# A change to a kernel

A Trainium2 kernel in raw Bass. Each change is traced through the code before it is run; then its result is given, and at the end why.

## The kernel

This version passes the check below. Parts that the changes do not touch are left out, as marked.

~~~python
import math
from contextlib import ExitStack
import numpy as np
import concourse.bass as bass
from concourse import mybir
F32 = mybir.dt.float32
F32R = mybir.dt.float32r
BF16 = mybir.dt.bfloat16
I32 = mybir.dt.int32
I16 = mybir.dt.int16
ALU = mybir.AluOpType
ACT = mybir.ActivationFunctionType
AX = mybir.AxisListType
P = 128
N = 3125
E = 50000
# ... lines 17 to 20 left out
NT = -(-N // P)
# ... lines 22 to 36 left out
EC = 12
EG = EC * P
NG = -(-E // EG)
LASTE = E - (NG - 1) * EG
REST, PART = divmod(LASTE, P)
CHUNKS = [EC] * (NG - 1) + [-(-LASTE // P)]
TSHIFT = P.bit_length() - 1
PAD_DST = -1000000
SLOTS = 5
ROUNDS = 3 * -(-NT // 2)
EXPS = ROW
ROWC = 384
XT = 8
MIX0 = 2
CUT = 18
LEAD = 2
AHEAD = 6
# ... lines 54 to 59 stand in the diff
BLOCKS = 7
BLOCK_TILES = [NT // BLOCKS + (i < NT % BLOCKS) for i in range(BLOCKS)]
FIRST_TILE = [sum(BLOCK_TILES[:b]) for b in range(BLOCKS)]
STEPS = [(e, i) for i in range(BLOCKS) for e in range(2)] + [(e, i) for e in range(2, NX) for i in range(BLOCKS)]
RAMP = 2 * BLOCKS
SHARE = RAMP + 1
FIRST_STEP = {e: STEPS.index((e, 0)) for e in range(NX)}
LAST_STEP = {e: STEPS.index((e, BLOCKS - 1)) for e in range(NX)}
SPLIT = {FIRST_STEP[e] - 2 + m: (e, m) for e in range(2, NX) for m in range(3)}
HALVES = [[(t, min(2, FIRST_TILE[b] + BLOCK_TILES[b] - t)) for t in range(FIRST_TILE[b], FIRST_TILE[b] + BLOCK_TILES[b], 2)]
          for b in range(BLOCKS)]
NA = 16
PAIRS = [range(t, min(t + 2, NT)) for t in range(0, NT, 2)]
PIECES = HALVES[0] + list(zip(FIRST_TILE[1:], BLOCK_TILES[1:]))
STRIP = 32
# ... lines 75 to 81 left out
    return slice(start, start + size) if isinstance(start, int) else bass.ds(start, size)
def need(eng, sem, count):
    if count > 0:
        eng.wait_ge(sem, count)
class Chain:
    def __init__(self, eng, sem):
        self.eng, self.sem, self.n = eng, sem, 0
    def link(self, ins):
        ins.then_inc(self.sem, 1)
        self.n += 1
        self.eng.wait_ge(self.sem, self.n)
def program(nc, a, out):
    with ExitStack() as ctx:
        def sb(name, shape, dt=F32):
            return ctx.enter_context(nc.sbuf_tensor(name, shape, dt))
# ... lines 97 to 104 stand in the diff
        b_seg = bank[6:8]
        with ExitStack() as late:
            def late_sb(name, columns_, dt=F32R):
                return late.enter_context(nc.sbuf_tensor(name, [P, columns_], dt))
            late_sb("under_rows", KC * NPAD, F32)
            even = [late_sb(f"even{i}", KC * MAXB) for i in range(2)]
            late_sb("under_rows_8", 8 * ROW - 2 * KC * MAXB, F32)
            g3_all = late_sb("gates3", NT * STRIP, F32)
            gT3 = late_sb("gatesT", TURNS * P)
            bo_split = late_sb("bo_split", F)[:, :]
            late_sb("under_sums", (NT + 1 - 8) * ROW - NT * STRIP - TURNS * P - F, F32)
            frh_all = late_sb("frh", KC * NPAD)
            frl_all = late_sb("frl", KC * NPAD)
            ew_all = late_sb("ew", 2 * 2 * 3 * KC * F)
            late_sb("under_slots", (SLOTS + 1) * EC * ROW - 2 * KC * NPAD - 2 * 2 * 3 * KC * F, F32)
# ... lines 120 to 145 left out
        ohT = [sb(f"ohT{i}", [P, EG], BF16) for i in range(2)]
        dstb = [sb(f"dstb{i}", [P, EG], I16) for i in range(2)]
        U = sb("U", [P, 2, 3, OC])
# ... lines 149 to 156 left out
        ident = ip[:, 0, :]
# ... lines 158 to 162 left out
        ones = sb("ones", [P, P])
        avg = sb("avg", [P, P])
        col_i = sb("col_i", [P, 1], I32)
        col_f = sb("col_f", [P, 1])
        src_l = sb("src_l", [P, NG, EC], I32)
# ... lines 168 to 170 left out
        rng_i = sb("rng_i", [NG, 6], I32)
        tab = sb("tab", [1, NG, 2], I32)
        first_f = sb("first_f", [P, NG])
        firstm = sb("firstm", [P, NG])
# ... lines 175 to 204 left out
        wr = sb("wr", [P, KC, NX])
        wr2 = sb("wr2", [P, KC, 2 * NX], F32R)
        brb = sb("brb", [P, NX])
        low = sb("low", [P, 1])
        low_i = sb("low_i", [P, 1], I32)
        keep = sb("keep", [P, 1])
        gred = sb("gred", [P, 4])
        fvec = sb("fvec", [P, 10, KC * NX])
        ftmp = sb("ftmp", [P, 2, KC * NX])
        faff = sb("faff", [P, 4, KC * NX])
        gate = sb("gate", [P, NT, NX])
        winv = sb("winv", [P, NT, H])
        uflat = U[:, :, :, :].rearrange("p a m n -> p (a m n)")
        early = uflat.bitcast(I32)
        dst_rows = early[0:NG, 0:EG]
# ... lines 220 to 227 stand in the diff
        ohf = [oh[i][:, :, :].rearrange("p c w -> p (c w)") for i in range(2)]
        wx = ohf[0][:, 0:KC * HW].rearrange("p (k n) -> p k n", k=KC)
        hbias = ohf[0][:, KC * HW:(KC + 1) * HW]
        wT = ohf[1][:, 0:KC * F].rearrange("p (c n) -> p c n", c=KC)
        bcolb = ohf[1][:, KC * F:KC * F + 256].rearrange("p (c m) -> p c m", c=KC)
        row_f = ohf[1][:, 1024:1024 + P]
        wpw = oT[:, 0:MC * 32].rearrange("p (c o) -> p c o", c=MC)
        S = ohf[1][:, 0:2 * XP].rearrange("p (k n) -> p k n", k=KC)
        kbuf = [U[:, i, 0, :] for i in range(2)]
        vbuf = [U[:, i, 1, :] for i in range(2)]
        qbuf = [U[:, i, 2, :] for i in range(2)]
        nspill = exr[:, :, :].rearrange("p t h -> p (t h)").bitcast(BF16)
        spill = [junk[:, :].bitcast(BF16)[:, i * 512:(i + 1) * 512] for i in range(2)]
        wrh, wrl = wr2[:, :, 0:NX], wr2[:, :, NX:2 * NX]
        bo_raw, bo_hi = wres[:, 0, :], wres[:, 1, :]
        names = ("rstd f0 inv_f0 n2 n t0 t1 t2 fsq no2 rs nf2 ff scale nb").split()
        nd = {k: nodes[:, i, :] for i, k in enumerate(names)}
        s = {}
# ... lines 246 to 252 stand in the diff
            "z_mm z_evac u_mm u_evac fsq_ready qk_ready eps_ready",
            "o_ready o_tr oT_ready r_mm mixed_ready no2_ready",
            "dstb_free win_tmp win_ready hte_ready z_part z_done zl_ready exp_done msg_ready",
            "seg_ready acc_done g_free xoT xhte xoh xseg",
            "ft_ready nf2_ready th_in th_out m_ready faff_in faff_out wr_hi wr_lo",
            "mx_tr mx_red mx_mm winv_ready weighed rstd_in rstd_out xs2_in xs2_ready tr2_done",
            "frh_ready frl_ready lg_mm sm_in sm_out gates g3_hi g3_in gt_tr gt_ready bo_clear bo_in bo_mm x2b ff_ready scaled rows_added",
            "w_hi w_lo h1_mm h1_r h1_hi h1_lo h2_mm h2_r h2_hi h2_lo y_mm y_add y_tile out_done out_act",
        ):
            s.update({k: sem(k) for k in names_.split()})
        x_part = [sem(f"x_part{i}") for i in range((NT - 1) // XT)]
        gath = [sem(f"gath{i}") for i in range(SLOTS)]
        dstl = [sem(f"dstl{i}") for i in range(2)]
        dstf = [sem(f"dstf{i}") for i in range(2)]
        x_back = [sem(f"x_back{i}") for i in range(2)]
# ... lines 268 to 277 left out
            pair, part = divmod(r, 3)
            start = 2 * pair * P
            return pair, range(2 * part, 2 * part + 2), start, min(2 * P, NPAD - start)
        def tiles_of(b):
            return range(FIRST_TILE[b], FIRST_TILE[b] + BLOCK_TILES[b])
        def outputs_of(b):
            for j in range(-(-columns(b) // P)):
                size = min(P, columns(b) - j * P)
                yield j, slice(j * P, j * P + size), bank[4 + j // 2][0:size, (j % 2) * F:(j % 2 + 1) * F]
        def store(eng, t, lo, hi, signal):
            eng.dma_start(out[t * P + lo:t * P + hi, :].rearrange("n (c f) -> n c f", c=KC), mixed[lo:hi, t]).then_inc(s[signal], 16)
        def turn_bank(n):
            return bank[n % 2] if n < NT else bank[6 + (n - NT) % 2]
        def project_bank(t):
            return bank[2 + t % AHEAD]
# ... lines 293 to 308 stand in the diff
                sp.dma_start(buf[0:PART, NG - 1, REST:REST + 1], a[flat][whole + REST * P:E][:, None]).then_inc(s["edges"], 16)
            for dst, src in (
                (wqkv, a["wqkv"].rearrange("(k p) n -> p k n", p=P)),
                (wpw, a["wpw"]), (mixvec[:, :, :], a["mixvec"]),
                (wres[:, :, :], a["wres"].rearrange("(c p) n -> p c n", p=P)),
                (bres[:, :], a["b_res"][None, :].broadcast_to([P, F])),
            ):
                sp.dma_start(dst, src).then_inc(s["w_mix"], 16)
            for dst, src in ((fvec[:, :, :], a["fvec"]), (wr[:, :, :], a["Wr"].rearrange("(k p) e -> p k e", p=P)),
                             (brb[:, :], a["br"][None, :].broadcast_to([P, NX]))):
                sp.dma_start(dst, src).then_inc(s["w_ffn"], 16)
            def targets(g):
# ... lines 321 to 329 stand in the diff
                    sp.dma_start(raw[e % 2][:, m], src).then_inc(w_raw[e % 2], 16)
            def rows_back(b):
                first_ = FIRST_TILE[b]
                whole_ = min(BLOCK_TILES[b], NT - 1 - first_)
                src = a["x"][first_ * P:(first_ + whole_) * P, :].rearrange("(t p) f -> p t f", p=P)
                sp.dma_start(xst[b % 2][:, 0:whole_, :], src).then_inc(x_back[b % 2], 16)
                if whole_ < BLOCK_TILES[b]:
                    sp.dma_start(xst[b % 2][0:LASTN, whole_, :], a["x"][(NT - 1) * P:N, :]).then_inc(x_back[b % 2], 16)
            for g in range(2, NG):
                if g == NT + MIX0 + 4:
                    sp.wait_ge(s["o_tr"], NT)
                    sp.wait_ge(s["no2_ready"], NT)
                    rows_back(0)
                    rows_back(1)
                targets(g)
                if g == NT + MIX0 + 4:
                    sp.wait_ge(s["u_mm"], 3 * NT)
                    sp.wait_ge(s["z_mm"], ROUNDS)
                    weights(0)
                    weights(1)
            sp.wait_ge(s["bo_clear"], 1)
            for q in range(STRIPS):
                for part in range(3):
                    row = q * STRIP + part * NX
                    sp.dma_start(bo_raw[row:row + NX, :], a["bo"]).then_inc(s["bo_in"], 16)
            for b in range(2, BLOCKS):
                sp.wait_ge(s["rows_added"], b - 1)
                rows_back(b)
            for e in range(2, NX):
                sp.wait_ge(s["w_hi"], 3 * (e - 1))
                sp.wait_ge(s["w_lo"], 3 * (e - 1))
                weights(e)
            full = (NX - 1) * BLOCKS
            for b in range(BLOCKS - 1):
                sp.wait_ge(s["y_add"], full + b + 1)
                for t in tiles_of(b):
                    store(sp, t, 0, P, "out_done")
            t = NT - 1
            sp.wait_ge(s["y_tile"], 1)
            store(sp, t - 2, 0, P, "out_done")
            sp.wait_ge(s["y_tile"], 3)
            store(sp, t, 0, EVEN_ROWS, "out_done")
            sp.wait_ge(s["out_done"], 16 * (NT - 1))
            sp.wait_ge(s["out_act"], 32)
        @block.gpsimd
        def _(pool):
            g = nc.gpsimd
            chain = Chain(pool, s["gchain"])
            g.memset(x_in[:, NT - 1, 0:F], 0.0).then_inc(s["x_pad"], 1)
            g.memset(ablk[:, :, :], 0.0).then_inc(s["ablk_zero"], 1)
            g.memset(ones[:, :], 1.0).then_inc(s["consts"], 1)
            chain.link(g.memset(ident[:, :], 0.0))
            g.affine_select(out=ident[:, :], in_=ident[:, :], compare_op=ALU.not_equal, fill=1.0, base=0,
                            pattern=[[-1, P]], channel_multiplier=1).then_inc(s["idn"], 1)
            g.memset(src_l[:, NG - 1, :], 0).then_inc(s["edge_fill"], 1)
            g.memset(dst_l[:, NG - 1, :], PAD_DST).then_inc(s["edge_fill"], 1)
            g.memset(ip[:, 1:MC + 1, :], 0.0).then_inc(s["consts"], 1)
            g.iota(row_i, pattern=[[1, P]], base=0, channel_multiplier=0).then_inc(s["consts"], 1)
# ... lines 388 to 406 stand in the diff
                need(pool, s["seg_ready"], grp - LEAD)
                for c in range(CHUNKS[grp]):
                    if c == 5:
                        need(pool, s["hte_ready"], grp - LEAD + 2)
                    if c == 9 and 0 <= t < NT:
                        pool.wait_ge(s["u_mm"], 3 * t + 3)
                    g.indirect_dma_start(
# ... lines 414 to 420 stand in the diff
            pool.wait_ge(s["r_mm"], NT)
            g.memset(bo_raw, 0.0).then_inc(s["bo_clear"], 1)
        @block.scalar
        def _(act):
            A = nc.scalar
# ... lines 426 to 432 stand in the diff
            act.wait_ge(s["wa_in"], 32)
            per_chunk = P // DH
            for c in range(KC):
                for q in range(per_chunk):
                    h = c * per_chunk + q
                    rows = slice(q * DH, (q + 1) * DH)
                    ins = A.copy(ablk[rows, c, h:h + H + 1:H], acol[rows, c:c + 3:2])
            ins.then_inc(s["wa_ready"], 1)
            act.wait_ge(s["wt_mm"], 1)
            A.copy(wx[:, :, 0:F], b_hte[:, :].rearrange("p (k f) -> p k f", k=KC)).then_inc(s["wx_ready"], 1)
            act.wait_ge(s["wa_mm"], 1)
            A.copy(wx[:, :, F:HW], b_z[:, 0:KC * 2 * H].rearrange("p (k h) -> p k h", k=KC)).then_inc(s["wx_ready"], 1)
            A.copy(hbias[:, F:HW], b_z[:, 64:64 + 2 * H]).then_inc(s["wx_ready"], 1)
            def turned(n):
                t = n % NT
                act.wait_ge(s["tr_done"], n + 1)
                A.copy(FM[:, :, t * P:(t + 1) * P], turn_bank(n)[:, 0:F].rearrange("p (k n) -> p k n", k=KC)).then_inc(s["fs_ready"], 1)
            def targets_part(t):
                act.wait_ge(s["hp_ready"], t + 1)
                A.activation(hst[:, t, :], project_bank(t)[:, F:HW], ACT.Identity, scale=nd["rstd"][:, t:t + 1]).then_inc(s["hst_done"], 1)
# ... lines 453 to 463 left out
            for t in range(NT):
# ... lines 465 to 467 left out
                if t == ROOT_AT:
                    inverse_root(nd["n"], nd["n2"], 2)
                if t == LOG_AT + 2:
# ... lines 471 to 498 left out
            def squares(t):
                for m in range(3):
                    act.wait_ge(s["u_mm"], 3 * t + m + 1)
                    if m == 1:
                        A.activation(kbuf[t % 2], b_k[:, :], ACT.Relu)
                    need(act, s["u_evac"], 3 * t + m - 1)
                    A.activation(spill[(3 * t + m) % 2], bank[m][:, :], ACT.Square, accum_out=sq3[t % 2][:, m:m + 1]).then_inc(s["u_evac"], 1)
            def epsilon(t):
# ... lines 507 to 511 left out
                chain.link(A.activation(vbuf[t % 2], b_v[:, :], ACT.Abs, bias=e[:, 1:2]))
# ... lines 513 to 515 left out
                A.activation(kbuf[t % 2], b_v[:, :], ACT.Sign, bias=e[:, 1:2]).then_inc(s["eps_ready"], 1)
# ... lines 517 to 535 left out
                act.wait_ge(w_raw[e % 2], 48 * (e // 2 + 1))
                if e < 2:
                    act.wait_ge(s["g_free"], NG - 3)
                else:
                    act.wait_ge(s[ends[m][0]], ends[m][1] * (LAST_STEP[e - 2] + 1))
                A.copy(ew[:, e % 2, 0, m], raw[e % 2][:, m]).then_inc(s["w_hi"], 1)
            def scale_in(tiles):
                chain.link(A.activation(nd["t1"][:, tiles], nd["t0"][:, tiles], ACT.Ln))
                A.activation(nd["rs"][:, tiles], nd["t1"][:, tiles], ACT.Exp, scale=-0.5).then_inc(s["rsq_out"], 1)
            exponentials(0)
            exponentials(1)
            act.wait_ge(s["rsq_in"], 4)
            chain.link(A.activation(tiny[:, 12:18], tiny[:, 6:12], ACT.Ln))
            A.activation(tiny[:, 18:24], tiny[:, 12:18], ACT.Exp, scale=-0.5).then_inc(s["rsq_out"], 1)
            act.wait_ge(s["baff_ready"], 1)
            for g in range(NG):
# ... lines 552 to 561 stand in the diff
                    batch_norm(r)
                if 0 <= t - 1 < NT:
                    mixed_out(t - 1)
                for r in late_rounds:
                    batch_norm(r)
                if g == NA + MIX0 + 1:
                    act.wait_ge(s["rsq_in"], 5)
                    scale_in(slice(0, NA))
                if NA + MIX0 + 2 <= g < NA + MIX0 + 2 + NA // 2:
                    for i in range(2):
                        norms(2 * (g - NA - MIX0 - 2) + i)
                if g == NT + MIX0:
                    act.wait_ge(s["rsq_in"], 6)
                    scale_in(slice(NA, NT))
                if g == NT + MIX0 + 1:
# ... lines 577 to 684 left out
        def _(pe):
            T = nc.tensor
            pe.wait_ge(s["idn"], 1)
            pe.wait_ge(s["wt_ready"], 1)
            for k in range(KC):
                for c in range(KC):
                    ins = T.transpose(b_hte[:, k * F + c * P:k * F + (c + 1) * P], wT[:, c, k * P:(k + 1) * P], ident[:, :])
            ins.then_inc(s["wt_mm"], 1)
            pe.wait_ge(s["wa_ready"], 2)
            for k in range(KC):
                for c in range(KC):
                    T.matmul(b_z[:, k * 2 * H:(k + 1) * 2 * H], wT[:, c, k * P:(k + 1) * P], ablk[:, c, :], start=(c == 0), stop=(c == KC - 1))
            for c in range(KC):
                ins = T.matmul(b_z[:, 64:64 + 2 * H], bcolb[:, c, :], ablk[:, c, :], start=(c == 0), stop=(c == KC - 1))
            ins.then_inc(s["wa_mm"], 1)
            def turn(n):
# ... lines 701 to 708 left out
                for c in range(KC):
                    ins = T.transpose(turn_bank(n)[:, c * P:(c + 1) * P], x_in[:, t, c * P:(c + 1) * P], ident[:, :])
                ins.then_inc(s["tr_done"], 1)
            def project(t):
                pe.wait_ge(s["fs_ready"], t + 1)
                need(pe, s["hst_done"], t - AHEAD + 1)
                for c in range(KC):
                    ins = T.matmul(project_bank(t)[:, 0:HW], FM[:, c, t * P:(t + 1) * P], wx[:, c, :], start=(c == 0), stop=(c == KC - 1))
                ins.then_inc(s["proj_mm"], 1)
            for t in range(AHEAD):
                turn(t)
            pe.wait_ge(s["wx_ready"], 3)
            for t in range(NT):
                project(t)
                if t + AHEAD < NT:
                    turn(t + AHEAD)
            pe.wait_ge(s["hst_done"], NT)
            pe.wait_ge(s["consts"], 6)
            pe.wait_ge(s["xs_ready"], 1)
            T.matmul(b_o[:, 0:F], avg[:, :], x_in[:, 0, 0:F], start=True, stop=True)
            for k in range(KC):
                ins = T.matmul(b_o[:, F + k:F + k + 1], x_in[:, 0, k * P:(k + 1) * P], avg[:, 0:1], start=True, stop=True)
            ins.then_inc(s["k_mm"], 1)
            for t in range(TURNED):
# ... lines 733 to 738 stand in the diff
                for t in tiles:
                    pe.wait_ge(s["shifted"], t + 1)
                    rows = P if t < NT - 1 else LASTN
                    for m in range(KC):
                        cols_ = slice(m * P, F + 1)
                        ins = T.matmul(bank[m][:, cols_], x_in[0:rows, t, m * P:(m + 1) * P], x_in[0:rows, t, cols_],
                                       start=(t == 0), stop=(t == NT - 1))
                return ins
            def spread():
                pe.wait_ge(s["w_mix"], 80)
                pe.wait_ge(s["s_copied"], 1)
                T.transpose(bank[1][:, 0:P], S[:, 0, P:F], ident[:, :]).then_inc(s["sym_tr"], 1)
                pe.wait_ge(s["s_copied"], 2)
                for m in range(KC):
                    for o, w in ((bank[2 + m][:, 0:512], slice(0, 512)), (bank[m][:, 0:256], slice(512, C2))):
                        for k in range(KC):
                            ins = T.matmul(o, S[:, k, m * P:(m + 1) * P], wqkv[:, k, w], start=(k == 0), stop=(k == KC - 1))
                ins.then_inc(s["sw_mm"], 1)
            def variances():
                pe.wait_ge(s["prod_ready"], 1)
                for c in range(MC):
                    for m in range(KC):
                        T.matmul(b_o[:, c:c + 1], prod[:, m, c * P:(c + 1) * P], ones[:, 0:1], start=(m == 0), stop=(m == KC - 1))
                    for m in range(KC):
                        ins = T.matmul(b_o[:, 8 + 2 * c:10 + 2 * c], wqkv[:, m, c * P:(c + 1) * P], dk[:, m, :], start=(m == 0), stop=(m == KC - 1))
# ... lines 764 to 768 left out
            def per_edge(g):
                par, w = g % 2, PARTS * H
                for c in range(CHUNKS[g]):
                    ins = T.matmul(b_hte[:, c * w:(c + 1) * w], ohT[par][:, c * P:(c + 1) * P], hsel[par][:, :], start=True, stop=True)
# ... lines 773 to 777 left out
            def sums_of(g):
                ch = CHUNKS[g]
                for c in range(ch):
                    ins = T.matmul(b_seg[g % 2][:, 0:ROW], oh[g % 2][:, c, :], G[g % SLOTS][:, c, :], start=(c == 0), stop=(c == ch - 1))
                return ins
            later = {}
            def more_targets(g):
                more = later[g] = pe.value_load(tab[0:1, g:g + 1, 1], min_val=0, max_val=NPAD // P)
# ... lines 786 to 803 left out
            def channels(r):
# ... lines 805 to 808 left out
                for i, c in enumerate(chunks):
                    for k in range(KC):
                        ins = T.matmul(b_z[:, i * 256:i * 256 + cols], wqkv[:, k, c * P:(c + 1) * P], FM[:, k, start:start + cols],
                                       start=(k == 0), stop=(k == KC - 1))
                ins.then_inc(s["z_mm"], 1)
            def u_rows(t):
# ... lines 815 to 817 left out
                for m in range(3):
                    for h in range(2):
                        c = 2 * m + h
                        ins = T.matmul(bank[m][:, h * 256:(h + 1) * 256], TT[t // 2 % 2][:, c, t % 2 * P:(t % 2 + 1) * P], ip[:, 0:c + 2:c + 1, :], start=True, stop=True)
                    ins.then_inc(s["u_mm"], 1)
            def out_features(t):
                pe.wait_ge(s["o_ready"], t + 1)
                need(pe, s["mixed_ready"], t)
                for c in range(4):
                    ins = T.transpose(b_o[:, c * P:(c + 1) * P], qbuf[t % 2][:, c * P:(c + 1) * P], ident[:, :])
                ins.then_inc(s["o_tr"], 1)
            def mixed_out(t):
                pe.wait_ge(s["oT_ready"], t + 1)
                for c in range(4):
                    half, src = divmod(c, 2)
                    ins = T.matmul(b_o[:, 0:F], oT[:, c * P:(c + 1) * P], wres[:, 2 * src + half, :], start=(c == 0), stop=(c == 3))
# ... lines 834 to 847 left out
            for g in range(1, NG):
# ... lines 849 to 858 left out
                if g == NG - 1:
                    pe.wait_ge(s["mx_tr"], 1)
                    T.transpose(b_hte[0:1, 0:P], mx2[:, 0:1], ident[:, :]).then_inc(s["mx_mm"], 1)
                    pe.wait_ge(s["mx_red"], 1)
                    T.matmul(b_hte[:, 256:257], ones[0:1, :], mxr[0:1, :], start=True, stop=True).then_inc(s["mx_mm"], 1)
# ... lines 864 to 872 left out
            def turn2(t, n, half, b):
# ... lines 874 to 877 left out
                for j in range(n):
                    for c in range(KC):
                        ins = T.transpose(bank[6 + half][:, j * F + c * P:j * F + (c + 1) * P], ACC[:, t + j, c * P:(c + 1) * P], ident[:, :])
                ins.then_inc(s["tr2_done"], n)
            def scores(b):
# ... lines 883 to 885 left out
                for j, t in enumerate(tiles_of(b)):
                    rows = slice(t * P, (t + 1) * P)
                    o = bank[7][:, j * 2 * NX:(j + 1) * 2 * NX]
                    for k in range(KC):
                        T.matmul(o, FRH[:, k, rows], wr2[:, k, :], start=(k == 0), stop=False)
                    for k in range(KC):
                        ins = T.matmul(o[:, 0:NX], FRL[:, k, rows], wrh[:, k, :], start=False, stop=(k == KC - 1))
                ins.then_inc(s["lg_mm"], 1)
            def split_product(out_, lh, ll, rh, rl, k):
                T.matmul(out_, lh, rh, start=(k == 0), stop=False)
                T.matmul(out_, lh, rl, start=False, stop=False)
                return T.matmul(out_, ll, rh, start=False, stop=(k == KC - 1))
# ... lines 898 to 944 left out
            def gates_turned():
                flat = g3_all[:, :]
                pe.wait_ge(s["g3_in"], 1)
                for i in range(TURNS):
                    rows = min(P, NT * STRIP - i * P)
                    ins = T.transpose(bank[6 + i // 4][0:rows, i % 4 * P:(i % 4 + 1) * P], flat[:, i * P:i * P + rows], ident[:, :])
                ins.then_inc(s["gt_tr"], 1)
            def shares(i):
                if i == 1:
                    pe.wait_ge(s["gt_ready"], 1)
                for t in PAIRS[i - 1]:
                    need(pe, s["x2b"], t - 1)
                    row = t % STRIPS * STRIP
                    T.matmul(bank[6 + t % 2][:, 0:F], gT3[row:row + STRIP, t // STRIPS * P:(t // STRIPS + 1) * P],
# ... lines 959 to 985 left out
        def _(dve):
# ... lines 987 to 1004 left out
            for c in range(KC):
                ins = V.tensor_scalar(bcolb[:, c, :], ones[:, :], bcol[:, c:c + 1], None, ALU.mult)
            ins.then_inc(s["wa_ready"], 1)
            dve.wait_ge(s["w_in"], 16)
            link(V.tensor_reduce(tiny[:, 0:KC], wT, AX.X, ALU.add))
            link(V.tensor_scalar(tiny[:, 0:KC], tiny[:, 0:KC], 1.0 / F, None, ALU.mult))
            for c in range(KC):
                ins = V.tensor_scalar(wT[:, c, :], wT[:, c, :], tiny[:, c:c + 1], None, ALU.subtract)
            ins.then_inc(s["wt_ready"], 1)
            def row_stats(t):
                return V.bn_stats(stats[:, t, :], x_in[:, t, 0:F])
            for n, part in enumerate(x_part):
                dve.wait_ge(part, 16)
                for j in range(XT):
                    row_stats(n * XT + j)
            dve.wait_ge(s["x_last"], 16)
            link(row_stats(NT - 1))
# ... lines 1022 to 1027 stand in the diff
                link(V.tensor_tensor(nd["t0"], nd["rstd"], nd["rstd"], ALU.mult))
                link(V.tensor_tensor(nd["t0"], nd["t0"], var, ALU.mult))
                link(V.tensor_scalar(nd["n2"], nd["t0"], float(F), MIN_NORM ** 2, ALU.mult, ALU.max))
                V.tensor_copy(nd["t2"], nd["n2"]).then_inc(s["rsq_in"], 1)
            def ball_ratio():
                dve.wait_ge(s["rsq_out"], 2)
                newton(nd["n"], nd["n2"], nd["t0"])
                link(V.tensor_tensor(nd["t0"], nd["n2"], nd["n"], ALU.mult))
                link(V.tensor_scalar(nd["t0"], nd["t0"], MAXNORM, None, ALU.min))
                link(V.tensor_scalar(nd["t1"], nd["t0"], -1.0, 1.0, ALU.mult, ALU.add))
                link(V.tensor_scalar(nd["t0"], nd["t0"], 1.0, None, ALU.add))
                link(V.reciprocal(nd["scale"], nd["t1"]))
                V.tensor_tensor(nd["t0"], nd["t0"], nd["scale"], ALU.mult).then_inc(s["rsq_in"], 1)
            def small_norms():
                x2, series = nd["no2"], nd["rs"]
                link(V.tensor_scalar(x2, nd["n2"], 0.01, None, ALU.min))
                link(V.tensor_scalar(series, x2, 1.0 / 9, 1.0 / 7, ALU.mult, ALU.add))
                for c in (1.0 / 5, 1.0 / 3, 1.0):
                    link(V.tensor_tensor(series, series, x2, ALU.mult))
                    link(V.tensor_scalar(series, series, c, None, ALU.add))
                link(V.tensor_scalar(nd["nf2"], nd["n2"], 0.01, None, ALU.is_lt))
            def row_scales():
                f0, t1, series = nd["f0"], nd["t1"], nd["rs"]
                dve.wait_ge(s["rsq_out"], 3)
                link(V.scalar_tensor_tensor(out=f0, in0=t1, scalar=0.5, in1=nd["n"], op0=ALU.mult, op1=ALU.mult))
                link(V.tensor_tensor(series, series, f0, ALU.subtract))
                link(V.tensor_tensor(series, series, nd["nf2"], ALU.mult))
                link(V.tensor_tensor(f0, f0, series, ALU.add))
                link(V.tensor_tensor(nd["scale"], nd["rstd"], f0, ALU.mult))
                V.scalar_tensor_tensor(out=nd["nb"], in0=mv[:, :, 0], scalar=-1.0, in1=nd["scale"], op0=ALU.mult, op1=ALU.mult).then_inc(s["rows_in"], 1)
            def project(t):
                dve.wait_ge(s["proj_mm"], t + 1)
# ... lines 1060 to 1075 stand in the diff
                project(t)
                if t in between:
                    between[t]()
            dve.wait_ge(s["hst_done"], NT)
            heads = hst[:, 0:NT, :]
            link(V.tensor_tensor(heads, heads, hbias[:, F:HW][:, None, :].broadcast_to([P, NT, 2 * H]), ALU.add))
            V.tensor_reduce(mx2[:, 0:1], hst[:, 0:NT, 0:H], AX.XY, ALU.max)
            link(V.tensor_reduce(mx2[:, 2:3], hst[:, 0:NT, H:2 * H], AX.XY, ALU.max))
            V.tensor_scalar(mx2[:, 1:2], mx2[:, 2:3], 0.0, None, ALU.max).then_inc(s["cm_in"], 1)
# ... lines 1085 to 1090 stand in the diff
            link(V.tensor_scalar(tiny[:, 0:1], b_hte[:, 256:257], SLOPE, None, ALU.mult))
            link(V.tensor_tensor(tiny[:, 1:2], tiny[:, 0:1], b_hte[:, 256:257], ALU.max))
            V.tensor_scalar(negc[:, :], tiny[:, 1:2], -1.0, None, ALU.mult).then_inc(s["exs_in"], 1)
            dve.wait_ge(s["k_mm"], 1)
            def shift(tiles):
                for t in tiles:
                    dve.wait_ge(s["tr_done"], NT + t + 1)
                    V.tensor_tensor(x_in[:, t, 0:F], x_in[:, t, 0:F], b_o[:, 0:F], ALU.subtract).then_inc(s["shifted"], 1)
            shift(range(4))
            V.tensor_copy(dk[:, :, 1], b_o[:, F:F + KC])
            V.tensor_copy(col_f[:, :], col_i[:, :])
            link(V.tensor_scalar(low_i[:, :], col_i[:, :], 3 * NX, None, ALU.bitwise_and))
            link(V.tensor_scalar(low[:, :], low_i[:, :], 2 * NX, None, ALU.is_equal))
            V.tensor_scalar(keep[:, :], low[:, :], -2.0, 1.0, ALU.mult, ALU.add)
            V.tensor_copy(row_f, row_i)
# ... lines 1106 to 1114 stand in the diff
            link(V.tensor_scalar(target[:, :], target[:, :], col_f[:, 0:1], None, ALU.add))
            link(V.scalar_tensor_tensor(out=target[:, :], in0=below[:, :], scalar=float(P), in1=target[:, :], op0=ALU.mult, op1=ALU.add))
            hht = hst[:, :, H:2 * H]
            link(V.tensor_copy(hst3[:, :, 0, :], hht))
            link(V.tensor_tensor(hrem[:, :, :], hht, hst3[:, :, 0, :], ALU.subtract))
            link(V.tensor_copy(hst3[:, :, 1, :], hrem[:, :, :]))
            link(V.tensor_tensor(hrem[:, :, :], hrem[:, :, :], hst3[:, :, 1, :], ALU.subtract))
            link(V.tensor_copy(hst3[:, :, 2, :], hrem[:, :, :]))
            turns_a = dve.alloc_register("dve_extra_a")
            turns_b = dve.alloc_register("dve_extra_b")
            dve.reg_mov(turns_a, 0)
            dve.reg_mov(turns_b, 0)
            tile_of, more_of = {}, {}
            def load_window(g):
                _, values = nc.values_load_multi_w_load_instructions(tab[0:1, g, :], engines=[mybir.EngineType.DVE], min_val=0, max_val=NT - 1,
# ... lines 1130 to 1135 left out
            def window(g):
# ... lines 1137 to 1141 left out
                dve.wait_ge(dstl[par] if g >= 2 else dstf[g], 16 * max(1, g // 2))
                edges = CHUNKS[g] * P
                V.tensor_scalar(ohT[par][:, 0:edges], dstb[par][:, 0:edges], target[:, g:g + 1], None, ALU.is_equal)
# ... lines 1145 to 1149 left out
            def scores(g):
# ... lines 1151 to 1158 left out
                with dve.If(more > 0):
                    V.memset(dcur[:, 0:1], 0.0)
                    with dve.Fori(1, more + 1) as w:
# ... lines 1162 to 1171 left out
                        V.tensor_scalar(ohT[par][:, 0:ch * P], dstb[par][:, 0:ch * P], dcur[:, 1:2], None, ALU.is_equal)
# ... lines 1173 to 1183 left out
            def onehot(out_, keys, par, ch):
                return V.tensor_tensor(out_, keys[:, :, None].broadcast_to([P, ch, P]),
                                       b_seg[par][:, ROWC:ROWC + P][:, None, :].broadcast_to([P, ch, P]), ALU.is_equal)
# ... lines 1187 to 1196 left out
            def messages(g):
# ... lines 1198 to 1201 left out
                V.tensor_tensor(m3, m3, exps(par, ch)[:, :, :, None].broadcast_to([P, ch, H, DH]), ALU.mult).then_inc(s["msg_ready"], 1)
# ... lines 1203 to 1241 left out
            link(V.tensor_tensor(dst_f[:, :, :], dst_f[:, :, :], first_f[:, :, None].broadcast_to([P, NG, EC]), ALU.subtract))
# ... lines 1243 to 1256 left out
            for q in range(P // 32):
                rows = slice(q * 32, (q + 1) * 32)
                V.tensor_tensor(ip[rows, 1:MC + 1, q * 32:(q + 1) * 32], wpw[rows],
                                mixvec[rows, 2, :][:, :, None].broadcast_to([32, MC, 32]), ALU.mult)
# ... lines 1261 to 1264 left out
            for t in range(0, NT, 5):
                y = ACC[:, t:t + 5, 0:F].rearrange("p t (h d) -> p t h d", h=H)
                V.tensor_tensor(y, y, exs[:, t:t + 5, :, None].broadcast_to([P, 5, H, DH]), ALU.mult)
# ... lines 1268 to 1291 left out
            def mix(t):
# ... lines 1293 to 1297 left out
                V.scalar_tensor_tensor(out=qbuf[par].rearrange("p (g d) -> p g d", d=32), in0=b_q[:, :].rearrange("p (g d) -> p g d", d=32),
                                       scalar=0.0, in1=ksum[:, :, None].broadcast_to([P, 16, 32]), op0=ALU.max, op1=ALU.mult).then_inc(s["qk_ready"], 1)
            def ratio(t):
# ... lines 1301 to 1303 left out
                link(V.tensor_tensor(b_v[:, :], b_v[:, :], kbuf[par], ALU.mult))
                link(V.tensor_tensor(vbuf[par], vbuf[par], y, ALU.mult))
                link(V.scalar_tensor_tensor(out=vbuf[par], in0=vbuf[par], scalar=-2.0, in1=y, op0=ALU.add, op1=ALU.mult))
                link(V.tensor_tensor(b_v[:, :], vbuf[par], b_v[:, :], ALU.mult))
                V.scalar_tensor_tensor(out=qbuf[par], in0=b_v[:, :], scalar=-1.0, in1=qbuf[par], op0=ALU.mult, op1=ALU.mult).then_inc(s["o_ready"], 1)
# ... lines 1309 to 1409 left out
            def node_rows(i):
# ... lines 1411 to 1415 left out
                link(V.tensor_tensor(y, y, winv[:, ts, :][:, :, :, None].broadcast_to([P, n, H, DH]), ALU.mult))
# ... lines 1417 to 1441 left out
            def softmax_in(b):
# ... lines 1443 to 1446 left out
                link(V.tensor_tensor(g_, g_, brb[:, None, :].broadcast_to([P, n, NX]), ALU.add))
                link(V.tensor_reduce(gred[:, 0:n], g_, AX.X, ALU.max))
                V.tensor_tensor(g_, g_, gred[:, 0:n, None].broadcast_to([P, n, NX]), ALU.subtract).then_inc(s["sm_in"], 1)
            def softmax_out(b):
# ... lines 1451 to 1455 left out
                link(V.tensor_tensor(g_, g_, gred[:, 0:n, None].broadcast_to([P, n, NX]), ALU.mult))
# ... lines 1457 to 1540 left out
def _layout(i):
# ... lines 1542 to 1547 left out
    def per_partition(v):
        return chunked(v).reshape(MC, P).T
    whole = (NG - 1) * EG
    tail = {k + "_t": g(k)[whole:whole + LASTE // P * P].reshape(LASTE // P, P).T for k in ("src", "dst")}
    arrays = {
        **tail,
        "x": g("x"), "src": g("src"), "dst": g("dst"),
        "src_l": g("src")[:whole].reshape(NG - 1, EC, P).transpose(2, 0, 1),
        "dst_l": g("dst")[:whole].reshape(NG - 1, EC, P).transpose(2, 0, 1),
        "WT": g("L0_gnn_W").T, "b": g("L0_gnn_b"), "bcol": g("L0_gnn_b").reshape(KC, P).T,
        "acol": np.concatenate([g("L0_gnn_a_src").reshape(KC, P).T, g("L0_gnn_a_trg").reshape(KC, P).T], axis=1),
        "wqkv": chunked(g("L0_mix_w_qkv")[:, :, 2]).reshape(C2, F).T,
# ... lines 1560 to 1562 left out
        "wres": g("L0_mix_w_res")[:, :, 0].T, "b_res": g("L0_mix_b_res"),
# ... lines 1564 to 1568 left out
def kernel(**inputs):
# ... lines 1570 to 1573 left out
    args = {k: nc.dram_tensor(f"in_{k}", v.shape, mybir.dt.from_np(v.dtype), kind="ExternalInput").ap() for k, v in arrays.items()}
    out = nc.dram_tensor("out", (N, F), F32, kind="ExternalOutput").ap()
# ... lines 1576 to 1578 left out
~~~

## The check

Each version is built for the chip and then run in the instruction-level simulator with its race detector on. The run must end, and the outputs must be finite and agree with the reference within bounds. A version can fail by a data race, a semaphore race, a deadlock, NaN or inf, wrong values, a read of memory that it has not written, or a refusal by the build. The simulator fills memory that was never written with NaN and refuses most reads of bytes that still belong to an earlier tile.

## Change 1, to the kernel above

~~~diff
--- before.py
+++ after.py
@@ -54,6 +54,7 @@
 TURNED = 8
 ROOT_AT = 5
 LOG_AT = 7
+TARGETS_IN = 11
 EARLY_NORMS = 13
 PARTS = 3
 XS = 4
@@ -97,8 +98,6 @@
         def sem(name):
             return ctx.enter_context(nc.semaphore(name))
         table = nc.dram_tensor("projected_rows", [NPAD, ROW], F32, kind="Internal").ap()
-        ranges = nc.dram_tensor("group_ranges", [2 * NG], I32, kind="Internal").ap()
-        firsts = nc.dram_tensor("group_firsts", [2 * NG], I32, kind="Internal").ap()
         dst16 = nc.dram_tensor("targets16", [NG * EG], I16, kind="Internal").ap()
         bank = [ctx.enter_context(nc.psum_tensor(f"bank{i}", [P, 512], F32)) for i in range(8)]
         b_q, b_k, b_v, b_o, b_z, b_hte = bank[:6]
@@ -220,8 +219,8 @@
         dst_l = early[:, EG:EG + NG * EC].rearrange("p (g c) -> p g c", c=EC)
         mod_l = early[:, EG + NG * EC:EG + 2 * NG * EC].rearrange("p (g c) -> p g c", c=EC)
         row_i = early[:, 2432:2432 + P]
-        first_i = early[:, 2560:2560 + NG]
-        firstm_i = early[:, 2560 + NG:2560 + 2 * NG]
+        rng_d = uflat[0:NG, 2560:2560 + 4 * NG]
+        rng_f = uflat[0:NG, 2560 + 4 * NG:2564 + 4 * NG]
         prod = uflat[:, 0:KC * C2].rearrange("p (k n) -> p k n", k=KC)
         xst = [uflat[:, i * XS * F:(i + 1) * XS * F].rearrange("p (t f) -> p t f", f=F) for i in range(2)]
         d16 = ohT[1][:, :].bitcast(I16)[0:NG, 0:EG]
@@ -246,7 +245,7 @@
         for names_ in (
             "x_pad x_last wa_in w_in b_in w_mix w_ffn edge_fill edges idn ablk_zero consts",
             "vchain achain gchain rsq_in rsq_out",
-            "wt_ready wt_mm wa_ready wa_mm wx_ready hst_done rng_ready rng_out rng_in d16_ready d16_out",
+            "wt_ready wt_mm wa_ready wa_mm wx_ready hst_done rng_ready rng_mm dst_in d16_ready d16_out",
             "rows_in xs_ready sym_tr tr_done fs_ready proj_mm hp_ready tout",
             "cm_in cm_tr cm_red cm_mm exs_in exs_out k_mm shifted cov_mm s_copied",
             "sw_mm prod_ready var_mm baff_ready acc_init",
@@ -293,16 +292,17 @@
         block = ctx.enter_context(nc.Block())
         @block.sync
         def _(sp):
-            sp.wait_ge(s["x_pad"], 1)
+            sp.dma_start(wT, a["WT"].rearrange("(c p) i -> p c i", p=P)).then_inc(s["w_in"], 16)
             full = (NT - 1) * P
             for part, t in zip(x_part, range(0, NT - 1, XT)):
                 sp.dma_start(x_in[:, t:t + XT, 0:F], a["x"][t * P:(t + XT) * P, :].rearrange("(t p) f -> p t f", p=P)).then_inc(part, 16)
+            sp.wait_ge(s["x_pad"], 1)
             sp.dma_start(x_in[0:LASTN, NT - 1, 0:F], a["x"][full:N, :]).then_inc(s["x_last"], 16)
             sp.wait_ge(s["edge_fill"], 2)
             whole = (NG - 1) * EG
-            sp.dma_start(dst_rows[0:NG - 1, :], a["dst"][0:whole].rearrange("(g e) -> g e", e=EG)).then_inc(s["edges"], 16)
-            sp.dma_start(dst_rows[NG - 1:NG, 0:LASTE], a["dst"][whole:E][None, :]).then_inc(s["edges"], 16)
-            sp.dma_start(dst_rows[NG - 1:NG, LASTE:EG], a["dst"][whole:whole + EG - LASTE][None, :]).then_inc(s["edges"], 16)
+            sp.dma_start(dst_rows[0:NG - 1, :], a["dst"][0:whole].rearrange("(g e) -> g e", e=EG)).then_inc(s["dst_in"], 16)
+            sp.dma_start(dst_rows[NG - 1:NG, 0:LASTE], a["dst"][whole:E][None, :]).then_inc(s["dst_in"], 16)
+            sp.dma_start(dst_rows[NG - 1:NG, LASTE:EG], a["dst"][whole:whole + EG - LASTE][None, :]).then_inc(s["dst_in"], 16)
             for buf, lay, flat in ((src_l, "src_l", "src"), (dst_l, "dst_l", "dst")):
                 sp.dma_start(buf[:, 0:NG - 1, :], a[lay]).then_inc(s["edges"], 16)
                 sp.dma_start(buf[:, NG - 1, 0:REST], a[flat + "_t"]).then_inc(s["edges"], 16)
@@ -321,9 +321,15 @@
                 edges = CHUNKS[g] * P
                 need(sp, s["dstb_free"], g - 1)
                 sp.dma_start(dstb[g % 2][:, 0:edges], dst16[g * EG:g * EG + edges][None, :].broadcast_to([P, edges])).then_inc(dstl[g % 2], 16)
+            sp.wait_ge(s["d16_ready"], 1)
+            sp.dma_start(dst16.rearrange("(g e) -> g e", e=EG), d16).then_inc(s["d16_out"], 16)
             for t in range(NT):
                 sp.wait_ge(s["hp_ready"], t + 1)
                 sp.dma_start(table[t * P:(t + 1) * P, :], ACC[:, t, :]).then_inc(s["tout"], 16)
+                if t == TARGETS_IN:
+                    sp.wait_ge(s["d16_out"], 16)
+                    for i in range(2):
+                        sp.dma_start(dstb[i][:, :], dst16[i * EG:(i + 1) * EG][None, :].broadcast_to([P, EG])).then_inc(dstf[i], 16)
             def weights(e):
                 for m, w in enumerate(("W1", "W2", "Wo")):
                     src = a[w][e:e + 1].rearrange("e (k p) f -> p (e k) f", p=P)
@@ -388,19 +394,6 @@
             g.iota(col_i[:, :], pattern=[[0, 1]], base=0, channel_multiplier=1).then_inc(s["consts"], 1)
             g.memset(avg[:, :], 1.0 / P).then_inc(s["consts"], 1)
             g.memset(x_in[:, :, F:XP], 1.0).then_inc(s["consts"], 1)
-            pool.wait_ge(s["rng_ready"], 1)
-            g.dma_start(ranges.rearrange("(g c) -> g c", c=2), rng_i[:, 0:2]).then_inc(s["rng_out"], 16)
-            for c in range(2):
-                g.dma_start(firsts[c * NG:(c + 1) * NG][:, None], rng_i[:, 2 + c:3 + c]).then_inc(s["rng_out"], 16)
-            pool.wait_ge(s["d16_ready"], 1)
-            g.dma_start(dst16.rearrange("(g e) -> g e", e=EG), d16).then_inc(s["d16_out"], 16)
-            pool.wait_ge(s["rng_out"], 48)
-            g.dma_start(tab[:, :, :], ranges.rearrange("(a g c) -> a g c", a=1, c=2)).then_inc(s["rng_in"], 16)
-            g.dma_start(first_i, firsts[None, 0:NG].broadcast_to([P, NG])).then_inc(s["rng_in"], 16)
-            g.dma_start(firstm_i, firsts[None, NG:2 * NG].broadcast_to([P, NG])).then_inc(s["rng_in"], 16)
-            pool.wait_ge(s["d16_out"], 16)
-            for i in range(2):
-                g.dma_start(dstb[i][:, :], dst16[i * EG:(i + 1) * EG][None, :].broadcast_to([P, EG])).then_inc(dstf[i], 16)
             def gather(grp):
                 slot, t = grp % SLOTS, grp - LEAD - MIX0
                 need(pool, s["g_free"], grp - SLOTS + 1)
@@ -414,7 +407,7 @@
                         out=G[slot][:, c, :], out_offset=None, in_=table[:, :],
                         in_offset=bass.IndirectOffsetOnAxis(ap=src_l[:, grp, c:c + 1], axis=0),
                     ).then_inc(gath[slot], 16)
-            pool.wait_ge(s["edges"], 16 * 9)
+            pool.wait_ge(s["edges"], 16 * 6)
             pool.wait_ge(s["tout"], 16 * NT)
             for grp in range(NG):
                 gather(grp)
@@ -426,7 +419,6 @@
             chain = Chain(act, s["achain"])
             for dst, src in ((acol[:, :], a["acol"]), (bcol[:, :], a["bcol"])):
                 act.dma_start(dst, src).then_inc(s["wa_in"], 16)
-            act.dma_start(wT, a["WT"].rearrange("(c p) i -> p c i", p=P)).then_inc(s["w_in"], 16)
             act.dma_start(hbias[:, 0:F], a["b"][None, :].broadcast_to([P, F])).then_inc(s["b_in"], 16)
             act.preload_act_table_set("natural_log_exp_and_others")
             act.wait_ge(s["ablk_zero"], 1)
@@ -552,10 +544,11 @@
                 t = g - MIX0
                 if 0 <= t - 1 < NT:
                     out_features(t - 1)
+                if 0 <= t < NT:
+                    squares(t)
                 if 1 <= g < NG - 1:
                     exponentials(g + 1)
                 if 0 <= t < NT:
-                    squares(t)
                     epsilon(t)
                 early_rounds, late_rounds = rounds_of(t) if -1 <= t < NT else ((), ())
                 for r in early_rounds:
@@ -733,6 +726,8 @@
                 turn(NT + t)
             pe.wait_ge(s["cm_in"], 1)
             T.transpose(b_hte[0:2, 0:P], mx2[:, 0:2], ident[:, :]).then_inc(s["cm_tr"], 1)
+            pe.wait_ge(s["rng_ready"], 1)
+            T.matmul(b_v[:, 0:4 * NG], ones[0:NG, :], rng_d, start=True, stop=True).then_inc(s["rng_mm"], 1)
             pe.wait_ge(s["cm_red"], 1)
             T.matmul(b_hte[:, 256:257], ones[0:2, :], mxr[:, :], start=True, stop=True).then_inc(s["cm_mm"], 1)
             def covariance(tiles):
@@ -1022,6 +1017,8 @@
             mean_and_variance()
             var = mv[:, :, 1]
             V.tensor_scalar(nd["t1"], var, LN_EPS, None, ALU.add).then_inc(s["rsq_in"], 1)
+            dve.wait_ge(s["dst_in"], 48)
+            V.tensor_copy(d16, dst_rows).then_inc(s["d16_ready"], 1)
             dve.wait_ge(s["rsq_out"], 1)
             newton(nd["rstd"], nd["t1"], nd["t0"])
             def row_norms():
@@ -1060,16 +1057,17 @@
                 V.scalar_tensor_tensor(out=ACC[:, t, :], in0=project_bank(t)[:, 0:ROW], scalar=nd["rstd"][:, t:t + 1],
                                        in1=hbias[:, 0:ROW], op0=ALU.mult, op1=ALU.add).then_inc(s["hp_ready"], 1)
             def largest():
-                dve.wait_ge(s["edges"], 16 * 9)
                 link(V.tensor_reduce(rng_i[:, 4:5], dst_rows, AX.X, ALU.max))
             def smallest():
                 link(V.tensor_reduce(rng_i[:, 2:3], dst_rows, AX.X, ALU.min))
                 V.tensor_scalar(rng_i[:, 3:4], rng_i[:, 2:3], P - 1, None, ALU.bitwise_and)
                 V.tensor_scalar(rng_i[:, 0:1], rng_i[:, 2:3], TSHIFT, None, ALU.arith_shift_right)
                 link(V.tensor_tensor(rng_i[:, 5:6], rng_i[:, 4:5], rng_i[:, 2:3], ALU.subtract))
-                V.tensor_scalar(rng_i[:, 1:2], rng_i[:, 5:6], TSHIFT, None, ALU.arith_shift_right).then_inc(s["rng_ready"], 1)
-            between = {ROOT_AT: row_norms, LOG_AT: ball_ratio, 9: small_norms, 11: row_scales,
-                       13: largest, 15: smallest, 18: lambda: V.tensor_copy(d16, dst_rows).then_inc(s["d16_ready"], 1)}
+                link(V.tensor_scalar(rng_i[:, 1:2], rng_i[:, 5:6], TSHIFT, None, ALU.arith_shift_right))
+                link(V.tensor_copy(rng_f, rng_i[:, 0:4]))
+                V.tensor_tensor(rng_d.rearrange("p (c g) -> p c g", c=4), ident[0:NG, 0:NG][:, None, :].broadcast_to([NG, 4, NG]),
+                                rng_f[:, :, None].broadcast_to([NG, 4, NG]), ALU.mult).then_inc(s["rng_ready"], 1)
+            between = {ROOT_AT: row_norms, LOG_AT: ball_ratio, 9: small_norms, 11: row_scales}
             dve.wait_ge(s["wx_ready"], 3)
             dve.wait_ge(s["b_in"], 16)
             for t in range(NT):
@@ -1085,6 +1083,8 @@
             link(V.memset(hst[:, NT, :], 0.0))
             link(V.tensor_tensor(exr[:, :, :], hst[:, 0:NT, 0:H], hst[:, 0:NT, H:2 * H], ALU.add))
             link(V.scalar_tensor_tensor(out=exr[:, :, :], in0=exr[:, :, :], scalar=SLOPE, in1=exr[:, :, :], op0=ALU.mult, op1=ALU.max))
+            largest()
+            smallest()
             dve.wait_ge(s["cm_tr"], 1)
             V.tensor_reduce(mxr[:, :], b_hte[0:2, 0:P], AX.X, ALU.max).then_inc(s["cm_red"], 1)
             dve.wait_ge(s["cm_mm"], 1)
@@ -1106,9 +1106,10 @@
             V.tensor_copy(dst_f[:, :, :], dst_l)
             link(V.tensor_scalar(mod_l, dst_l, P - 1, None, ALU.bitwise_and))
             V.tensor_copy(mod_f[:, :, :], mod_l)
-            dve.wait_ge(s["rng_in"], 48)
-            V.tensor_copy(firstm[:, :], firstm_i)
-            link(V.tensor_copy(first_f[:, :], first_i))
+            dve.wait_ge(s["rng_mm"], 1)
+            V.tensor_copy(tab[:, :, :].rearrange("a g c -> a c g"), b_v[0:1, 0:2 * NG].rearrange("a (c g) -> a c g", c=2))
+            V.tensor_copy(firstm[:, :], b_v[:, 3 * NG:4 * NG])
+            link(V.tensor_copy(first_f[:, :], b_v[:, 2 * NG:3 * NG]))
             link(V.tensor_scalar(below[:, :], firstm[:, :], col_f[:, 0:1], None, ALU.is_gt))
             V.tensor_scalar(above[:, :], below[:, :], -1.0, 1.0, ALU.mult, ALU.add)
             link(V.tensor_tensor(target[:, :], first_f[:, :], firstm[:, :], ALU.subtract))
~~~

### Trace

1. The diff in order.
 - Constant `TARGETS_IN = 11`. The DRAM scratch `ranges` and `firsts` goes.
 - `first_i`, `firstm_i` in U become `rng_d` (columns 2560 up) and `rng_f`, both on partitions 0:NG.
 - Semaphores `rng_out`, `rng_in` become `rng_mm`, `dst_in`.
 - SP: takes the `wT` load; `x_pad` wait moves down; three `dst_rows` loads count on `dst_in`; SP stores `dst16` and loads `dstb` at t == 11.
 - Pool: range and dst16 DMAs go; `edges` wait falls from 144 to 96.
 - ACT: `wT` load goes; `squares(t)` moves before `exponentials(g + 1)`.
 - PE: new matmul into `b_v[:, 0:4 * NG]`.
 - DVE: d16 copy moves early; `largest` loses its `edges` wait; `largest` and `smallest` move after the projections; `tab`, `firstm`, `first_f` come from `b_v`.

2. Sizes. EG = 12·128 = 1536 and NG = ceil(50000/1536) = 33. `dst_rows` ends at column 1536, `dst_l` at 1932, `mod_l` at 2328. `row_i` occupies 2432 to 2560, `rng_d` 2560 to 2692, `rng_f` 2692 to 2696. The old `first_i` and `firstm_i` ended at 2626, so the end grows by 70 columns. OC is not printed, but `qbuf` views U's last axis as 16 groups of 32, so OC = 512 and U has 3072 columns. No overlap and no overrun.

3. `wT` on SP. Does anything else write `ohf[1]` first? `bcolb` begins at column KC·F and `wT` ends there. DVE still waits `dve.wait_ge(s["w_in"], 16)`. This closes.

4. `x_pad` moved. The eight-tile loads cover tiles 0 to 23; the Pool memset touches only tile NT-1 = 24, whose load follows the wait. Closed.

5. d16 path. DVE waits `dst_in` 48, which is exactly three DMAs of 16, and copies `dst_rows` to `d16` (in `ohT[1]`), with `d16_ready`. SP waits it, stores to `dst16`, and after the table store of tile 11 waits `d16_out` 16 before loading `dstb[0]`, `dstb[1]`. Could this stall? DVE needs `dst_in`; SP issues those loads after `x_pad` and `edge_fill`, which Pool raises without waiting on DVE in the printed lines. SP then waits for `d16_ready`, which needs no later SP DMA. No cycle here.

6. The range matmul. Operands are `ones[0:33, :]` and `rng_d`, both fp32 SBUF from partition 0, output 132 columns of `b_v`, which is bank 2 by `bank[:6]`. Was bank 2 still in use by the projections? `project_bank(t)` includes bank 2, but PE has waited `cm_in`, which DVE raises after every `project(t)` read and after its wait on `hst_done` NT. Meanwhile the second turns use banks 6 and 7, the covariance banks 0 and 1, and `k_mm` bank 3. The next printed writer of bank 2 is `spread()`, behind `s_copied`; covariance cannot finish before the shifts beyond `shift(range(4))`, which are not printed before the `b_v` reads on DVE. That ordering looks closed.

7. Deadlock around it? DVE raises `cm_in`, later runs `largest` and `smallest` to `rng_ready`, then waits `cm_tr`. PE issues `cm_tr`, then waits `rng_ready`, then waits `cm_red`. Each wait is met by work earlier on the other queue. No cycle.

8. The values: `rng_d[g, c·33 + g'] = ident[g, g'] * rng_f[g, c]`, so summing over 33 rows with ones broadcasts column c. Column 0 is the tile index, 1 the extra turns, 2 the first node, 3 its remainder. `tab` takes columns 0:66 as (c g), `first_f` 66:99, `firstm` 99:132. The indices agree with the old layout. A DVE read of PSUM is legal, one PSUM input each.

9. The split of `edges`. Before, nine DMAs counted: three for `dst_rows`, three for `src_l`, three for `dst_l`. Now six remain, 96, and Pool's `16 * 6` agrees. Which readers depended on the removed DVE line `dve.wait_ge(s["edges"], 16 * 9)`? It stood in `largest`, run at t == 13, and ordered everything later on DVE after all nine loads. Later on DVE come
 `V.tensor_copy(dst_f[:, :, :], dst_l)` and
 `link(V.tensor_scalar(mod_l, dst_l, P - 1, None, ALU.bitwise_and))`.
 The bytes are written by `sp.dma_start(buf[:, NG - 1, 0:REST], a[flat + "_t"])` and its two companions, which increment `edges` only.

10. Does some other wait cover `dst_l` on DVE? `dst_in` 48 concerns three earlier DMAs. The Trainium skill's DMA page states that completion is not FIFO per issuing engine and that only the full count shows a DMA's data landed. Besides, the `dst_l` DMAs are issued after the `dst_in` ones, so even queue order would not help.

11. Transitive routes. Before the `dst_f` copy DVE waits `rng_mm`, `tr_done`, `k_mm`, `cm_mm`, `cm_tr`, `hst_done`, `proj_mm`, `wx_ready`, `b_in`, `rsq_out`: all from PE, ACT, or other loads. The printed PE waits on that path are `consts`, `xs_ready`, `cm_in`, `rng_ready`, `cm_red`, `fs_ready`, `hst_done`; none follows `edges`. Pool is the one printed engine still waiting on `edges`, and it does so just before the gathers, beside `tout`; no printed DVE wait before the copy depends on a gather. Lines 987 to 1004 and some ACT lines are left out, so an `edges` wait there cannot be excluded by reading; no printed line supplies one. The Pool memset of `dst_l` is ordered, since SP waits `edge_fill` 2 before `dst_in`. The load itself is not.

12. ACT reorder. `squares(t)` now waits `u_mm` up to 3t + 3 before `exponentials(g + 1)`. Whether PE's `u_rows(t)` stands before its need of those exponentials is in left-out lines, so this stays undecided.

13. Weighing. The new matmul, layouts and d16 chain close. The moved wait leaves DVE reads of `dst_l` unordered with its three loading DMAs. The timing would usually favour the load, so finite correct values are likely, but the missing order holds on every schedule and a race detector would report it, ahead of the undecided ACT reorder. The forecast is a data race on `dst_l`.

Verdict before the run: it fails with a data race (chance of passing: 12 in 100).

### Result

The version failed with a data race.

~~~text
RaceCondition: Single-core race (core 0)
READ(U) without proper synchronization with prior op WRITE(U) that updates edges to 64, but this READ only waited on edges >= 0. The prior op is SDMA packets on HWDGE queue of SP (qSPDynamicHW) engines 0,1,2,3,4,5,6,7,8,9,10,11,12,13,14,15 (#11 on engine 0).
Prior Instruction I-65 :  SP DMACopy out=[dt.int32@U_set+1536:[[3072, 128], [1, 384]]] in=[dt.int32@in_dst_l_set:[[384, 128], [1, 384]]] queue=qSPDynamicHW mode=Copy oob_is_err=True cce_op=AluOpType.bypass single_packet=False ant_dge_precooked=True  update:S[edges]+=16
Current Instruction I-11691 : DVE TensorCopy out=[dt.float32@dst_f_set:[[396, 128], [1, 396]]] in=[dt.int32@U_set+1536:[[3072, 128], [1, 396]]] 
~~~

## Trying a fix

Step 9 found this: `edges` 64 is the first `dst_l` load after three `src_l` loads, columns 1536 to 1920 of U, and DVE's `dst_f` copy counted `edges >= 0`. A wait for all six loads, 96, before that copy also covers the `mod_l` read.

~~~diff
--- before.py
+++ after.py
@@ -1104,4 +1104,5 @@
             V.tensor_scalar(keep[:, :], low[:, :], -2.0, 1.0, ALU.mult, ALU.add)
             V.tensor_copy(row_f, row_i)
+            dve.wait_ge(s["edges"], 16 * 6)
             V.tensor_copy(dst_f[:, :, :], dst_l)
             link(V.tensor_scalar(mod_l, dst_l, P - 1, None, ALU.bitwise_and))
~~~

The full count of 96 needs all three `dst_l` loads to have landed, so both DVE reads become ordered. SP issues the six loads before it waits for `d16_ready`, and they need only Pool's fills, so the wait adds no cycle. The remaining risk is a fault hidden behind this race, chiefly the earlier `squares(t)` against left-out PE lines, or the new `tab` write. A pass is likely. Chance of passing: 88 in 100.

The patched version passed the check.

The pass confirms that the added wait closes the race; the patched version was not run on a chip. It cures the fault and keeps every part of the change. Since `edges` also counts the three `src_l` loads, DVE waits for those too, which it does not need at this point; a semaphore of their own for the `dst_l` loads would avoid that. The doubts about `squares(t)` and `tab` brought no failure in this run.

## Why change 1 failed

The rule is the one that step 10 takes from the Trainium skill's DMA page: only the full count shows that data has landed. Before the change, the wait for 144 in `largest` ran at t == 13 and covered all nine loads for every later DVE instruction. A chip is exposed too, since nothing orders the read after the load.

The trace in hindsight. Steps 9 to 11 decided it: the removed wait, the readers it had covered, and the search for another route. Step 11 is wrong in one item and short in two lists. It counts `rng_mm` among the DVE waits before the `dst_f` copy, but `dve.wait_ge(s["rng_mm"], 1)` stands after that copy and the `mod_l` lines. Its list of DVE waits leaves out the printed `w_in`, `x_part` and `x_last`, and `dst_in`, which step 10 treats. Its list of PE waits also leaves out the printed `idn`, `wt_ready`, `wa_ready` and `wx_ready`. Its conclusion is unharmed, since none of these waits follows `edges`. Step 11 left lines 987 to 1004 open; the message settles that no DVE wait on `edges` there covered the read. Steps 5 to 7 (the `d16` chain, bank 2, the waits around `rng_mm`) and step 12's doubt about the ACT reorder rested partly on left-out lines; the patched version keeps all of those changes and passes, which settles them for the simulator only.

To carry over. When a change splits one DMA semaphore in two and removes or replaces the old wait, list every later access which the old wait covered, on that engine or on another engine ordered through it, and find for each a full-count wait on the semaphore that its own load now increments, either on its own engine or on another engine whose later signal it waits for.
